# A change to a kernel

A Trainium2 kernel in Tile for eight cores. Each change is traced through the code before it is run; then its result is given, and at the end why.

## The inputs

From the reference program:

~~~python
kernel_name = 'mk_adj_resnorm_d1_adj_r2_b74223'
_drawn_inputs = setup_float32
def setup_float32(seed: int=0):
    np.random.seed(seed)
    _w = jnp.asarray
    def _rec_inputs():
        import jax
        import jax.numpy as jnp
        _gk = jax.random.key(0)
        x = -0.000125 + 0.9999 * jax.random.normal(jax.random.fold_in(_gk, 1), (16, 512, 512), jnp.float32)
        _a = jax.random.bernoulli(jax.random.fold_in(_gk, 2), 0.0078125, (16, 512, 512))
        _a = jnp.logical_or(_a, jnp.swapaxes(_a, -1, -2))
        _a = jnp.logical_or(_a, jnp.eye(512, dtype=bool))
        _af = _a.astype(jnp.float32)
        _af = _af * jax.random.uniform(jax.random.fold_in(_gk, 3), (16, 512, 512), jnp.float32, 0.05, 0.999994)
        adj = _af
        return (x, adj)
    x, adj = _rec_inputs()
    def _L0_gnn_setup():
        import jax, jax.numpy as jnp
        import numpy as np
        B, N, H, E = (64, 256, 512, 4)
        BN_EPS = 1e-05
        key = jax.random.key(0)
        ks = jax.random.split(key, 6)
        x = jax.random.normal(ks[0], (B, N, H), dtype=jnp.float32)
        adj = jax.random.uniform(ks[1], (B, N, N), dtype=jnp.float32)
        stdv = 1.0 / np.sqrt(H)
        expert_w = jax.random.uniform(ks[2], (E, H, H), minval=-stdv, maxval=stdv, dtype=jnp.float32)
        r_std = 1.0 / np.sqrt(H)
        router_w = jax.random.uniform(ks[3], (H, E), minval=-r_std, maxval=r_std, dtype=jnp.float32)
        router_b = jax.random.uniform(ks[4], (E,), minval=-r_std, maxval=r_std, dtype=jnp.float32)
        bn_gamma = jnp.ones((E, H), dtype=jnp.float32)
        bn_beta = jnp.zeros((E, H), dtype=jnp.float32)
        return {'x': x, 'adj': adj, 'router_w': router_w, 'router_b': router_b, 'expert_w': expert_w, 'bn_gamma': bn_gamma, 'bn_beta': bn_beta}
    _L0_gnn_all = _L0_gnn_setup()
    _L0_gnn_in = {k: v for k, v in _L0_gnn_all.items() if k in ('router_w', 'router_b', 'expert_w', 'bn_gamma', 'bn_beta')}
    del _L0_gnn_all
    return {'x': x, 'adj': adj, 'L0_gnn_router_w': _L0_gnn_in['router_w'], 'L0_gnn_router_b': _L0_gnn_in['router_b'], 'L0_gnn_expert_w': _L0_gnn_in['expert_w'], 'L0_gnn_bn_gamma': _L0_gnn_in['bn_gamma'], 'L0_gnn_bn_beta': _L0_gnn_in['bn_beta']}
def setup_float32(seed=0):
    import zlib
    import numpy as np
    out = dict(_drawn_inputs(seed))
    spreads = {'L0_gnn_bn_gamma': (1.0, 0.2), 'L0_gnn_bn_beta': (0.0, 0.1)}
    factors = {}
    for name, (base, spread) in spreads.items():
        noise = np.random.default_rng([zlib.crc32(name.encode()), seed]).standard_normal(out[name].shape)
        drawn = base * np.exp(spread * noise) if base else spread * noise
        out[name] = jnp.asarray(drawn.astype(out[name].dtype))
    for name, factor in factors.items():
        out[name] = (out[name] * factor).astype(out[name].dtype)
    return out
def setup_inputs():
    return {k: jnp.asarray(v).astype(jnp.bfloat16) for k, v in setup_float32(0).items()}
~~~

## The kernel

This version passes the check below.

~~~python
import contextlib
import numpy as np
from concourse import bass, mybir
from concourse.libnrt import PhysicalAddress, get_dma_mask_from_physical, logical_to_physical_core_id
BF = mybir.dt.bfloat16
F32 = mybir.dt.float32
U32 = mybir.dt.uint32
AF = mybir.ActivationFunctionType
ALU = mybir.AluOpType
AX = mybir.AxisListType
ET = mybir.EngineType
EPS = 1e-5
MSGS = [(0, 0, 1), (0, 1, 1), (0, 2, 1), (0, 3, 1), (1, 0, 2), (1, 2, 2)]
NMSG = len(MSGS)
NEAR, FAR = (1, 4, 5), (2, 3, 6, 7)
SEMS = [(0, (r,)) for r in NEAR + FAR] + [(1, NEAR)] + [(1, (r,)) for r in FAR] + [(i, g) for i in range(2, NMSG) for g in (NEAR, FAR)]
NSEM = 3 + len(SEMS)
SPLIT = ((0, 0), (0, 1))
WARM = (512, 512, 512, 256)
LAST = ((0, 192), (192, 384), (384, 512))
ROWS = 7 + len(LAST)
ACT_KC = 3
SUB_KC = (0, 1, 2)
def _sem(i, r):
    return 3 + next(k for k, (m, g) in enumerate(SEMS) if m == i and r in g)
def input_shard_spec():
    s = (("core_a", "core_b", "hbm"), None, None)
    return {"x": s, "adj": s}
def _consts():
    c = np.zeros((128, 160), np.float32)
    c[:, 0:128] = np.eye(128, dtype=np.float32)
    for p in range(128):
        row = min(p % ROWS, 7)
        for j in range(2):
            c[p, 128 + j * 4 + row % 4] = 1.0
        c[p, 144] = row // 4
        c[p, 145:149] = range(4)
    return c
def kernel(tc, ins, outs):
    nc = tc.nc
    out = outs[0]
    x_d, adj_d = ins["x"], ins["adj"]
    rw_d, rb_d = ins["L0_gnn_router_w"], ins["L0_gnn_router_b"]
    w_d, gam_d, bet_d = ins["L0_gnn_expert_w"], ins["L0_gnn_bn_gamma"], ins["L0_gnn_bn_beta"]
    cst_d = nc.inline_tensor(_consts(), name="gnn_consts")
    out_v = out.rearrange("b (p t) k -> p b t k", t=4)
    x_v = x_d.rearrange("b (p t) h -> b p t h", t=4)
    adj_v = adj_d.rearrange("b (p t) m -> b p t m", t=4)
    w_v = w_d.rearrange("e (c p) k -> p e c k", p=128)
    with contextlib.ExitStack() as es:
        sb = es.enter_context(tc.sbuf_pool(name="sb", bufs=1))
        ps_mm = es.enter_context(tc.psum_pool(name="psmm", bufs=6))
        ps_s = es.enter_context(tc.psum_pool(name="pss", bufs=2))
        def T(shape, dt, name):
            return sb.tile(shape, dt, name=name)
        adj = [T([128, 4, 512], BF, f"adj{b}") for b in range(2)]
        x = [T([128, 4, 512], BF, f"x{b}") for b in range(2)]
        adjT = [T([128, 4, 512], BF, f"adjT{b}") for b in range(2)]
        PT = [T([128, 4, 512], BF, f"PT{b}") for b in range(2)]
        W = [T([128, 4, 512], BF, f"W{b}") for b in range(2)]
        oT = [T([128, 4, 512], BF, "oT0")]
        yT = [T([128, 4, 512], BF, f"yT{b}") for b in range(2)]
        yo = [T([128, n, 512], BF, f"yo{i}") for i, (_, _, n) in enumerate(MSGS)]
        rx = [[T([128, n, 512], BF, f"rx{r}_{i}") for i, (_, _, n) in enumerate(MSGS)] for r in range(1, 8)]
        cst = T([128, 160], F32, "cst")
        ident = cst[:, 0:128]
        identb = T([128, 128], BF, "identb")
        onesb = T([128, 512], BF, "onesb")
        ones = T([128, 128], F32, "ones")
        eps = T([128, 1], F32, "eps")
        warm = T([128, 1], F32, "warm")
        rw = T([128, 4, 4], BF, "rw")
        rwf = T([128, 4, 4], F32, "rwf")
        prod = [T([128, 5, 4], F32, f"prod{b}") for b in range(2)]
        rb = T([1, 4], BF, "rb")
        gb = T([128, 2, 4, 4], BF, "gb")
        gbs = T([128, 2, 2, 4, 4], F32, "gbs")
        gbT = T([128, 2, 2, 4], F32, "gbT")
        s8 = [T([128, 8], F32, f"s8_{b}") for b in range(2)]
        mx8 = [T([128, 8], F32, f"mx8_{b}") for b in range(2)]
        idx8 = [T([128, 8], U32, f"idx8_{b}") for b in range(2)]
        idf = T([128, 2], F32, "idf")
        idd = T([ROWS, 1], F32, "idd")
        oh = T([128, 2, 4], F32, "oh")
        pts = [T([128, 4], F32, f"pts{b}") for b in range(2)]
        ptb = [T([128, 4, 2], BF, f"ptb{b}") for b in range(2)]
        st1 = T([128, ROWS], F32, "st1")
        st2 = T([128, ROWS], F32, "st2")
        pay0 = T([ROWS, 1], F32, "pay0")
        pay1 = T([ROWS, 128], F32, "pay1")
        pay2 = T([ROWS, 128], F32, "pay2")
        recv0 = T([8 * ROWS, 1], F32, "recv0")
        recv1 = T([8 * ROWS, 128], F32, "recv1")
        recv2 = T([8 * ROWS, 128], F32, "recv2")
        sel = T([8 * ROWS, 2, 4], BF, "sel")
        sels = T([8 * ROWS, 2, 4], F32, "sels")
        cnt = T([128, 2], F32, "cnt")
        rc = T([128, 2], F32, "rc")
        mean = T([128, 2, 4], F32, "mean")
        m2 = T([128, 2, 4], F32, "m2")
        rs = T([128, 2, 4], F32, "rs")
        betb = T([128, 2, 4], BF, "betb")
        nbeta = T([128, 2, 4], F32, "nbeta")
        junk = T([128, 512], BF, "junk")
        oG = [T([128, 4, 512], BF, f"oG{b}") for b in range(2)]
        nmg = T([128, 2, 4], F32, "nmg")
        shared = [recv0[:], recv1[:], recv2[:]] + [t[:] for r in rx for t in r]
        with tc.collective(replica_groups=[list(range(8))], shared_outs=shared, sems=NSEM + 1) as cc:
            with tc.manual_schedule(engines={ET.PE, ET.DVE, ET.Activation}):
                for t in range(4):
                    nc.sync.dma_start(out=adj[0][:, t:t + 1, :], in_=adj_v[0, :, t:t + 1, :])
                for s0, ns in ((0, 1), (1, 1), (2, 2)):
                    nc.sync.dma_start(out=x[0][:, s0:s0 + ns, :], in_=x_v[0, :, s0:s0 + ns, :])
                nc.sync.dma_start(out=rb[:], in_=rb_d[:].unsqueeze(0))
                nc.sync.dma_start(out=rw[:], in_=rw_d.rearrange("(c p) e -> p c e", p=128))
                nc.sync.dma_start(out=adj[1][:], in_=adj_v[1])
                nc.sync.dma_start(out=x[1][:], in_=x_v[1])
                for g, src in enumerate((gam_d, bet_d)):
                    nc.sync.dma_start(out=gb[:, g, :, :], in_=src.rearrange("e (c p) -> p e c", p=128))
                nc.gpsimd.memset(identb[:], 0.0)
                nc.gpsimd.affine_select(out=identb[:], in_=identb[:], compare_op=ALU.not_equal, fill=1.0, base=0, pattern=[[-1, 128]], channel_multiplier=1)
                nc.gpsimd.dma_start(out=cst[:], in_=cst_d[:, :])
                nc.vector.memset(onesb[:], 1.0)
                nc.vector.memset(eps[:], EPS)
                nc.vector.memset(ones[:], 1.0)
                nc.vector.memset(st1[:, 8:ROWS], 0.0)
                for b in range(2):
                    nc.vector.memset(s8[b][:], -3.0e38)
                    nc.vector.memset(prod[b][:, 4, :], 0.0)
                nc.scalar.activation(warm[:], eps[:], AF.Abs_reciprocal_sqrt)
                wps = ps_s.tile([128, 512], F32, name="wps", tag="s")
                for n in WARM:
                    nc.tensor.matmul(wps[:, 0:n], lhsT=onesb[:, 0:128], rhs=onesb[:, 0:n], start=True, stop=True)
                def transposes(b):
                    for t in range(4):
                        pt = ps_mm.tile([128, 4, 128], BF, name="pt", tag="mm")
                        for s in range(4):
                            nc.tensor.transpose(pt[:, s, :], adj[b][:, t, s:512:4], identb[:])
                        if b == 1 and t == 0:
                            route(0)
                        if t % 2 == 1:
                            nc.vector.tensor_copy(adjT[b][:, :, t * 128:(t + 1) * 128], pt[:])
                        else:
                            nc.scalar.copy(adjT[b][:, :, t * 128:(t + 1) * 128], pt[:])
                def colsum(b):
                    cs = ps_s.tile([128, 4], F32, name="cs", tag="s")
                    for hc in range(4):
                        for s in range(4):
                            nc.tensor.matmul(cs[:, hc:hc + 1], lhsT=x[b][:, s, hc * 128:(hc + 1) * 128], rhs=onesb[:, 0:1], start=(s == 0), stop=(s == 3))
                    nc.vector.tensor_tensor(prod[b][:, 0:4, :], rwf[:], cs[:].unsqueeze(2).broadcast_to([128, 4, 4]), op=ALU.mult)
                def route(b):
                    sc = ps_s.tile([128, 20], F32, name="sc", tag="s")
                    nc.tensor.matmul(sc[:], lhsT=ones[:], rhs=prod[b][:].rearrange("p c e -> p (c e)"), start=True, stop=True)
                    nc.vector.tensor_reduce(s8[b][:, 0:4], sc[:].rearrange("p (c e) -> p e c", c=5), axis=AX.X, op=ALU.add)
                    nc.vector.max(mx8[b][:], s8[b][:])
                    nc.vector.max_index(idx8[b][:], mx8[b][:], s8[b][:])
                    e = nc.sync.value_load(idx8[b][0:1, 0:1], min_val=0, max_val=3)
                    nc.sync.dma_start(out=W[b][:], in_=w_v[:, bass.ds(e, 1), :, :].rearrange("p o c k -> p (o c) k"))
                    nc.vector.tensor_copy(idf[:, b:b + 1], idx8[b][:, 0:1])
                def pmm(b, ps, hc, s):
                    nc.tensor.matmul(ps[:], lhsT=x[b][:, s, hc * 128:(hc + 1) * 128], rhs=adjT[b][:, s, :], start=(s == 0), stop=(s == 3))
                def evac_p(b, hc, ps):
                    if hc % 2 == 0:
                        nc.vector.tensor_scalar(PT[b][:, hc, :], ps[:], 1.0, 0.0, op0=ALU.mult, op1=ALU.add, accum_out=pts[b][:, hc:hc + 1])
                    else:
                        nc.scalar.activation(PT[b][:, hc, :], ps[:], AF.Identity, accum_out=pts[b][:, hc:hc + 1])
                def split_sums(b):
                    nc.vector.tensor_copy(ptb[b][:, :, 0], pts[b][:])
                    nc.vector.tensor_tensor(ptb[b][:, :, 1], pts[b][:], ptb[b][:, :, 0], op=ALU.subtract)
                def out_sums(b):
                    sm = ps_s.tile([128, 4, 2], F32, name="sm", tag="s")
                    for kc in range(4):
                        for hc in range(4):
                            nc.tensor.matmul(sm[:, kc, :], lhsT=W[b][:, hc, kc * 128:(kc + 1) * 128], rhs=ptb[b][:, hc, :], start=(hc == 0), stop=(hc == 3))
                    nc.vector.tensor_reduce(st1[:, 4 * b:4 * b + 4], sm[:], axis=AX.X, op=ALU.add)
                def square(ps, row, n0, n1):
                    nc.scalar.activation(junk[:, n0:n1], ps[:], AF.Square, accum_out=st2[:, row:row + 1])
                def omm(b, kc, n0, n1, row=None, sq=True):
                    row = 4 * b + kc if row is None else row
                    ps = ps_mm.tile([128, n1 - n0], F32, name="mm", tag="mm")
                    for hc in range(4):
                        nc.tensor.matmul(ps[:], lhsT=W[b][:, hc, kc * 128:(kc + 1) * 128], rhs=PT[b][:, hc, n0:n1], start=(hc == 0), stop=(hc == 3))
                    if sq:
                        square(ps, row, n0, n1)
                    return ps
                def centred(b, kc, n0, n1, src, eng=None):
                    (eng or nc.vector).tensor_scalar(oG[b][:, kc, n0:n1], src[:], mean[:, b, kc:kc + 1], gbT[:, 0, b, kc:kc + 1], op0=ALU.subtract, op1=ALU.mult)
                transposes(0)
                nc.vector.tensor_scalar(rwf[:], rw[:], 1.0 / 512.0, None, op0=ALU.mult)
                for b in range(2):
                    nc.vector.tensor_copy(prod[b][0:1, 4, :], rb[:])
                p0 = [ps_mm.tile([128, 512], F32, name="mm", tag="mm") for _ in range(4)]
                for n0 in (0, 256):
                    for s in range(2):
                        for hc in range(4):
                            nc.tensor.matmul(p0[hc][:, n0:n0 + 256], lhsT=x[0][:, s, hc * 128:(hc + 1) * 128], rhs=adjT[0][:, s, n0:n0 + 256], start=(s == 0 and n0 == 0), stop=False)
                for hc in range(4):
                    for s in range(2, 4):
                        pmm(0, p0[hc], hc, s)
                    if hc == 1:
                        colsum(0)
                    if hc == 2:
                        transposes(1)
                    evac_p(0, hc, p0[hc])
                colsum(1)
                for hc in range(4):
                    ps = ps_mm.tile([128, 512], F32, name="mm", tag="mm")
                    for s in range(4):
                        pmm(1, ps, hc, s)
                    if hc == 0:
                        route(1)
                    evac_p(1, hc, ps)
                nc.vector.tensor_tensor(oh[:], cst[:, 145:149].unsqueeze(1).broadcast_to([128, 2, 4]), idf[:].unsqueeze(2).broadcast_to([128, 2, 4]), op=ALU.is_equal)
                nc.vector.tensor_tensor(idd[:], idf[0:ROWS, 1:2], idf[0:ROWS, 0:1], op=ALU.subtract)
                nc.vector.scalar_tensor_tensor(pay0[:], idd[:], cst[0:ROWS, 144:145], idf[0:ROWS, 0:1], op0=ALU.mult, op1=ALU.add)
                inc = cc.remote_dma_broadcast_einops(recv0[:], pay0[:], remote_sem=cc.sems[0], local_sem=cc.sems[NSEM], repeat="R p c -> S (R p) c")
                cc.wait_inc(cc.sems[0], inc, acquire=[recv0[:]])
                for g in range(2):
                    nc.vector.tensor_tensor(gbs[:, g], gb[:, g].unsqueeze(1).broadcast_to([128, 2, 4, 4]), oh[:].unsqueeze(3).broadcast_to([128, 2, 4, 4]), op=ALU.mult)
                    nc.vector.tensor_reduce(gbT[:, g, :, :], gbs[:, g].rearrange("p j e c -> p j c e"), axis=AX.X, op=ALU.add)
                split_sums(1)
                def raw(kc):
                    ps = omm(0, kc, 0, 512, sq=False)
                    nc.vector.tensor_scalar(oT[0][:, kc, :], ps[:], 1.0, 0.0, op0=ALU.mult, op1=ALU.add, accum_out=st1[:, kc:kc + 1])
                    square(ps, kc, 0, 512)
                raw(0)
                nc.vector.scalar_tensor_tensor(sel[:], idf[0:8 * ROWS, :].unsqueeze(2).broadcast_to([8 * ROWS, 2, 4]), recv0[:], cst[0:8 * ROWS, 128:136].rearrange("p (j w) -> p j w", j=2), op0=ALU.is_equal, op1=ALU.mult)
                raw(1)
                nc.vector.tensor_copy(betb[:], gbT[:, 1, :, :])
                nc.vector.tensor_scalar(nbeta[:], gbT[:, 1, :, :], -1.0, None, op0=ALU.mult)
                raw(2)
                cps = ps_s.tile([128, 2], F32, name="cps", tag="s")
                nc.tensor.matmul(cps[:], lhsT=onesb[0:8 * ROWS, 0:128], rhs=sel[:, :, 0], start=True, stop=True)
                nc.vector.tensor_scalar(cnt[:], cps[:], 512.0, 1.0, op0=ALU.mult, op1=ALU.max)
                nc.vector.reciprocal(rc[:], cnt[:])
                nc.vector.tensor_tensor(sels[:], sel[:], rc[0:8 * ROWS, :].unsqueeze(2).broadcast_to([8 * ROWS, 2, 4]), op=ALU.mult)
                out_sums(1)
                raw(3)
                late = [(1, 0, 0, 512, omm(1, 0, 0, 512))]
                tp = ps_s.tile([ROWS, 128], F32, name="tp", tag="s")
                nc.tensor.transpose(tp[:], st1[:], ident)
                nc.vector.tensor_copy(pay1[:], tp[:])
                inc = cc.remote_dma_broadcast_einops(recv1[:], pay1[:], remote_sem=cc.sems[1], local_sem=cc.sems[NSEM], repeat="R p c -> S (R p) c")
                cc.wait_inc(cc.sems[1], inc, acquire=[recv1[:]])
                late.append((1, 1, 0, 512, omm(1, 1, 0, 512)))
                o12 = omm(1, 2, 0, 512)
                q1 = ps_s.tile([128, 2, 4], F32, name="q1", tag="s")
                nc.tensor.matmul(q1[:].rearrange("p j w -> p (j w)"), lhsT=recv1[:], rhs=sels[:].rearrange("p j w -> p (j w)"), start=True, stop=True)
                nc.vector.tensor_copy(mean[:], q1[:])
                nc.vector.scalar_tensor_tensor(m2[:], mean[:], -1.0, mean[:], op0=ALU.mult, op1=ALU.mult)
                nc.vector.scalar_tensor_tensor(nmg[:], mean[:], -1.0, gbT[:, 0, :, :], op0=ALU.mult, op1=ALU.mult)
                centred(0, 2, 0, 256, oT[0][:, 2, 0:256], nc.gpsimd)
                for a in late:
                    centred(*a)
                o13 = [omm(1, 3, n0, n1, 7 + i) for i, (n0, n1) in enumerate(LAST)]
                tiles = [(b, t) for b in range(2) for t in range(4)]
                z = {}
                def halves(ap):
                    return [ap.rearrange("p (c k) -> p c k", c=4)[:, 0:4:3, :], ap[:, 128:384].rearrange("p (c k) -> p c k", c=2)]
                def z_start(bt):
                    xt = x[bt[0]][:, bt[1], :]
                    if bt in SPLIT:
                        z[bt] = [ps_mm.tile([128, 2, 128], F32, name="mm", tag="mm") for _ in range(2)]
                        for zt, xh in zip(z[bt], halves(xt)):
                            nc.tensor.matmul(zt[:], lhsT=identb[:], rhs=xh, start=True, stop=False)
                    else:
                        z[bt] = [ps_mm.tile([128, 512], F32, name="mm", tag="mm")]
                        nc.tensor.matmul(z[bt][0][:], lhsT=identb[:], rhs=xt, start=True, stop=False)
                    for kc in SUB_KC:
                        nc.tensor.matmul(zs(bt, kc), lhsT=betb[:, bt[0], kc:kc + 1].broadcast_to([128, 128]), rhs=identb[:], start=False, stop=False)
                def zs(bt, kc):
                    if len(z[bt]) == 2:
                        return z[bt][kc in (1, 2)][:, kc // 2, :]
                    return z[bt][0][:, kc * 128:(kc + 1) * 128]
                tp2 = ps_s.tile([ROWS, 128], F32, name="tp2", tag="s")
                nc.tensor.transpose(tp2[:], st2[:], ident)
                z_start(tiles[0])
                nc.scalar.copy(pay2[:], tp2[:])
                inc = cc.remote_dma_broadcast_einops(recv2[:], pay2[:], remote_sem=cc.sems[2], local_sem=cc.sems[NSEM], repeat="R p c -> S (R p) c")
                cc.wait_inc(cc.sems[2], inc, acquire=[recv2[:]])
                cc.wait_inc(cc.sems[NSEM], 3 * nc.gpsimd.remote_dma_broadcast_local_sem_inc, acquire_for_writing=[pay0[:], pay1[:], pay2[:]], block_collective=True)
                for kc in (0, 3, 1):
                    centred(0, kc, 0, 512, oT[0][:, kc, :])
                centred(0, 2, 256, 512, oT[0][:, 2, 256:512])
                def centred_act(b, kc, n0, n1, src):
                    nc.scalar.activation(oG[b][:, kc, n0:n1], src[:], AF.Identity, bias=nmg[:, b, kc:kc + 1], scale=gbT[:, 0, b, kc:kc + 1])
                for (n0, n1), ps in zip(LAST, o13):
                    centred_act(1, 3, n0, n1, ps)
                q2 = ps_s.tile([128, 2, 4], F32, name="q2", tag="s")
                nc.tensor.matmul(q2[:].rearrange("p j w -> p (j w)"), lhsT=ident, rhs=m2[:].rearrange("p j w -> p (j w)"), start=True, stop=False)
                nc.tensor.matmul(q2[:].rearrange("p j w -> p (j w)"), lhsT=recv2[:], rhs=sels[:].rearrange("p j w -> p (j w)"), start=False, stop=True)
                nc.scalar.activation(rs[:], q2[:], AF.Abs_reciprocal_sqrt, bias=eps[:])
                z_start(tiles[1])
                z_start(tiles[2])
                def relu(b, n0, n1, kcs, eng=None):
                    for kc in kcs:
                        if kc == ACT_KC:
                            nc.scalar.activation(yT[b][:, kc, n0:n1], oG[b][:, kc, n0:n1], AF.Relu, bias=gbT[:, 1, b, kc:kc + 1], scale=rs[:, b, kc:kc + 1])
                        else:
                            (eng or nc.vector).tensor_scalar(yT[b][:, kc, n0:n1], oG[b][:, kc, n0:n1], rs[:, b, kc:kc + 1], nbeta[:, b, kc:kc + 1], op0=ALU.mult, op1=ALU.max)
                sm_ = {bt: [T([128, k], F32, f"{n}{bt[0]}{bt[1]}") for n, k in (("bs", 12), ("mv", 2), ("r", 1), ("nm", 1))] for bt in tiles}
                def tile_mm(bt):
                    b, t = bt
                    n = len(z[bt])
                    last = (3, 2) if n == 2 else (2,)
                    for kc in (0, 3, 1, 2):
                        nc.tensor.matmul(zs(bt, kc), lhsT=yT[b][:, kc, t * 128:(t + 1) * 128], rhs=identb[:], start=False, stop=(kc in last))
                def more(k):
                    z_start(tiles[k])
                def stats_part(bt, h):
                    bs = sm_[bt][0]
                    zt = z[bt][h]
                    nc.vector.bn_stats(bs[:, 6 * h:6 * h + 6], zt[:].rearrange("p c k -> p (c k)") if bt in SPLIT else zt[:])
                def stats_end(bt):
                    bs, mv, r_, nm = sm_[bt]
                    nc.vector.bn_aggr(mv[:], bs[:, 0:6 * len(z[bt])])
                    nc.scalar.activation(r_[:], mv[:, 1:2], AF.Abs_reciprocal_sqrt, bias=eps[:])
                def tile_out(bt):
                    bs, mv, r_, nm = sm_[bt]
                    i, u = next((i, bt[1] - t0) for i, (b, t0, n) in enumerate(MSGS) if b == bt[0] and t0 <= bt[1] < t0 + n)
                    nc.vector.scalar_tensor_tensor(nm[:], mv[:, 0:1], -1.0, r_[:], op0=ALU.mult, op1=ALU.mult)
                    if len(z[bt]) == 2:
                        ya, yb = halves(yo[i][:, u, :])
                        za, zb = z[bt]
                        nc.scalar.activation(ya, za[:], AF.Identity, bias=nm[:], scale=r_[:])
                        nc.vector.tensor_scalar(yb, zb[:], mv[:, 0:1], r_[:], op0=ALU.subtract, op1=ALU.mult)
                    else:
                        nc.scalar.activation(yo[i][:, u, :], z[bt][0][:], AF.Identity, bias=nm[:], scale=r_[:])
                relu(0, 0, 128, (3, 0, 1, 2))
                relu(0, 128, 256, (2,), nc.gpsimd)
                relu(0, 256, 512, (2,), nc.gpsimd)
                tile_mm((0, 0))
                relu(0, 128, 256, (3,))
                centred_act(1, 2, 0, 512, o12)
                stats_part((0, 0), 0)
                stats_part((0, 0), 1)
                stats_end((0, 0))
                relu(0, 128, 256, (0, 1))
                tile_mm((0, 1))
                tile_out((0, 0))
                relu(0, 256, 512, (3,))
                stats_part((0, 1), 0)
                stats_part((0, 1), 1)
                stats_end((0, 1))
                relu(0, 256, 512, (0, 1))
                tile_out((0, 1))
                z_start(tiles[3])
                tile_mm((0, 2))
                tile_mm((0, 3))
                z_start(tiles[4])
                z_start(tiles[5])
                stats_part((0, 2), 0)
                stats_end((0, 2))
                relu(1, 0, 512, (0,))
                tile_out((0, 2))
                z_start(tiles[6])
                stats_part((0, 3), 0)
                stats_end((0, 3))
                relu(1, 0, 512, (3, 1))
                tile_out((0, 3))
                z_start(tiles[7])
                relu(1, 0, 512, (2,))
                for t in range(4):
                    tile_mm((1, t))
                stats_part((1, 0), 0)
                stats_end((1, 0))
                for t in range(1, 4):
                    stats_part((1, t), 0)
                    stats_end((1, t))
                    tile_out((1, t - 1))
                tile_out((1, 3))
            def store(r, i, src, eng=nc.sync):
                b, t0, nt = MSGS[i]
                eng.dma_start(out=out_v[:, 2 * r + b, t0:t0 + nt, :], in_=src[:])
            for arm in tc.SwitchCoreId([ET.Pool, ET.SP]):
                rank = arm.logical % 8
                base = arm.logical - rank
                if rank == 0:
                    count = {r: get_dma_mask_from_physical(logical_to_physical_core_id(base + r, arm.node_id_4), arm.pa.phys).bit_count()
                             for r in range(1, 8)}
                    store(0, 0, yo[0])
                    for k, (i, group) in enumerate(SEMS):
                        eng = nc.gpsimd if group[0] in NEAR and (i, group[0]) != (0, 1) else nc.sync
                        if i > 0 and group == NEAR:
                            store(0, i, yo[i], nc.gpsimd)
                        cc.wait_inc(cc.sems[3 + k], sum(count[r] for r in group), acquire=[rx[r - 1][i][:] for r in group])
                        for r in group:
                            store(r, i, rx[r - 1][i], eng)
                else:
                    d = PhysicalAddress.from_phys(logical_to_physical_core_id(base, arm.node_id_4), node_id=arm.node_id_4)
                    mask = get_dma_mask_from_physical(arm.pa.phys, d.phys)
                    for i in range(NMSG):
                        cc.remote_dma(rx[rank - 1][i][:], yo[i][:], remote_sem=cc.sems[_sem(i, rank)],
                                      pid=d.pnc, routing_id=d.rid, dma_engine_mask=mask)
~~~

## The check

Each version is built for the chip and then run in the instruction-level simulator with its race detector on. The run must end, and the outputs must be finite and agree with the reference within bounds. A version can fail by a data race, a semaphore race, a deadlock, NaN or inf, wrong values, a read of memory that it has not written, or a refusal by the build. The simulator fills memory that was never written with NaN and refuses most reads of bytes that still belong to an earlier tile. Tile gives a tile its slot at its first write; tiles of one tag take their slots in the order in which the code first writes them, while other ready work may be reordered; a deadlock over slots is found when the kernel is built.

## Change 1, to the kernel above

~~~diff
--- before.py
+++ after.py
@@ -12,17 +12,20 @@
 EPS = 1e-5
 MSGS = [(0, 0, 1), (0, 1, 1), (0, 2, 1), (0, 3, 1), (1, 0, 2), (1, 2, 2)]
 NMSG = len(MSGS)
+PAIRS = ((1,), (2, 3), (4, 5), (6, 7))
 NEAR, FAR = (1, 4, 5), (2, 3, 6, 7)
-SEMS = [(0, (r,)) for r in NEAR + FAR] + [(1, NEAR)] + [(1, (r,)) for r in FAR] + [(i, g) for i in range(2, NMSG) for g in (NEAR, FAR)]
-NSEM = 3 + len(SEMS)
+SEMS = [(0, (r,)) for r in (1, 2, 4, 3, 5, 6, 7)] + [(1, NEAR), (1, (2, 3)), (1, (6, 7))] + [(i, g) for i in range(2, NMSG) for g in (NEAR, FAR)]
+NSEM = 1 + len(SEMS)
 SPLIT = ((0, 0), (0, 1))
 WARM = (512, 512, 512, 256)
 LAST = ((0, 192), (192, 384), (384, 512))
 ROWS = 7 + len(LAST)
 ACT_KC = 3
 SUB_KC = (0, 1, 2)
+def _slot(k):
+    return k if k < 2 else k + 1
 def _sem(i, r):
-    return 3 + next(k for k, (m, g) in enumerate(SEMS) if m == i and r in g)
+    return _slot(next(k for k, (m, g) in enumerate(SEMS) if m == i and r in g))
 def input_shard_spec():
     s = (("core_a", "core_b", "hbm"), None, None)
     return {"x": s, "adj": s}
@@ -60,8 +63,8 @@
         W = [T([128, 4, 512], BF, f"W{b}") for b in range(2)]
         oT = [T([128, 4, 512], BF, "oT0")]
         yT = [T([128, 4, 512], BF, f"yT{b}") for b in range(2)]
-        yo = [T([128, n, 512], BF, f"yo{i}") for i, (_, _, n) in enumerate(MSGS)]
-        rx = [[T([128, n, 512], BF, f"rx{r}_{i}") for i, (_, _, n) in enumerate(MSGS)] for r in range(1, 8)]
+        yo = [T([128, 4, 512], BF, f"yo{b}") for b in range(2)]
+        rx = {p: [T([128, len(p), n, 512], BF, f"rx{p[0]}_{i}") for i, (_, _, n) in enumerate(MSGS)] for p in PAIRS}
         cst = T([128, 160], F32, "cst")
         ident = cst[:, 0:128]
         identb = T([128, 128], BF, "identb")
@@ -104,7 +107,7 @@
         junk = T([128, 512], BF, "junk")
         oG = [T([128, 4, 512], BF, f"oG{b}") for b in range(2)]
         nmg = T([128, 2, 4], F32, "nmg")
-        shared = [recv0[:], recv1[:], recv2[:]] + [t[:] for r in rx for t in r]
+        shared = [recv0[:], recv1[:], recv2[:]] + [t[:] for p in PAIRS for t in rx[p]]
         with tc.collective(replica_groups=[list(range(8))], shared_outs=shared, sems=NSEM + 1) as cc:
             with tc.manual_schedule(engines={ET.PE, ET.DVE, ET.Activation}):
                 for t in range(4):
@@ -117,9 +120,9 @@
                 nc.sync.dma_start(out=x[1][:], in_=x_v[1])
                 for g, src in enumerate((gam_d, bet_d)):
                     nc.sync.dma_start(out=gb[:, g, :, :], in_=src.rearrange("e (c p) -> p e c", p=128))
+                nc.sync.dma_start(out=cst[:], in_=cst_d[:, :])
                 nc.gpsimd.memset(identb[:], 0.0)
                 nc.gpsimd.affine_select(out=identb[:], in_=identb[:], compare_op=ALU.not_equal, fill=1.0, base=0, pattern=[[-1, 128]], channel_multiplier=1)
-                nc.gpsimd.dma_start(out=cst[:], in_=cst_d[:, :])
                 nc.vector.memset(onesb[:], 1.0)
                 nc.vector.memset(eps[:], EPS)
                 nc.vector.memset(ones[:], 1.0)
@@ -317,15 +320,15 @@
                     nc.scalar.activation(r_[:], mv[:, 1:2], AF.Abs_reciprocal_sqrt, bias=eps[:])
                 def tile_out(bt):
                     bs, mv, r_, nm = sm_[bt]
-                    i, u = next((i, bt[1] - t0) for i, (b, t0, n) in enumerate(MSGS) if b == bt[0] and t0 <= bt[1] < t0 + n)
+                    y = yo[bt[0]][:, bt[1], :]
                     nc.vector.scalar_tensor_tensor(nm[:], mv[:, 0:1], -1.0, r_[:], op0=ALU.mult, op1=ALU.mult)
                     if len(z[bt]) == 2:
-                        ya, yb = halves(yo[i][:, u, :])
+                        ya, yb = halves(y)
                         za, zb = z[bt]
                         nc.scalar.activation(ya, za[:], AF.Identity, bias=nm[:], scale=r_[:])
                         nc.vector.tensor_scalar(yb, zb[:], mv[:, 0:1], r_[:], op0=ALU.subtract, op1=ALU.mult)
                     else:
-                        nc.scalar.activation(yo[i][:, u, :], z[bt][0][:], AF.Identity, bias=nm[:], scale=r_[:])
+                        nc.scalar.activation(y, z[bt][0][:], AF.Identity, bias=nm[:], scale=r_[:])
                 relu(0, 0, 128, (3, 0, 1, 2))
                 relu(0, 128, 256, (2,), nc.gpsimd)
                 relu(0, 256, 512, (2,), nc.gpsimd)
@@ -369,26 +372,47 @@
                     stats_end((1, t))
                     tile_out((1, t - 1))
                 tile_out((1, 3))
-            def store(r, i, src, eng=nc.sync):
+            def rows(b, t0, nt):
+                return yo[b][:, t0:t0 + nt, :]
+            def own(b, t0, nt, eng=nc.sync):
+                eng.dma_start(out=out_v[:, b, t0:t0 + nt, :], in_=rows(b, t0, nt))
+            def landed(i, r):
+                p = next(p for p in PAIRS if r in p)
+                return rx[p][i][:, p.index(r)]
+            def store(i, r, eng=nc.sync):
                 b, t0, nt = MSGS[i]
-                eng.dma_start(out=out_v[:, 2 * r + b, t0:t0 + nt, :], in_=src[:])
+                eng.dma_start(out=out_v[:, 2 * r + b, t0:t0 + nt, :], in_=landed(i, r))
+            def store_pair(i, p):
+                b, t0, nt = MSGS[i]
+                nc.sync.dma_start(out=out_v[:, 2 * p[0] + b:2 * p[-1] + b + 1:2, t0:t0 + nt, :], in_=rx[p][i][:])
             for arm in tc.SwitchCoreId([ET.Pool, ET.SP]):
                 rank = arm.logical % 8
                 base = arm.logical - rank
                 if rank == 0:
                     count = {r: get_dma_mask_from_physical(logical_to_physical_core_id(base + r, arm.node_id_4), arm.pa.phys).bit_count()
                              for r in range(1, 8)}
-                    store(0, 0, yo[0])
-                    for k, (i, group) in enumerate(SEMS):
-                        eng = nc.gpsimd if group[0] in NEAR and (i, group[0]) != (0, 1) else nc.sync
-                        if i > 0 and group == NEAR:
-                            store(0, i, yo[i], nc.gpsimd)
-                        cc.wait_inc(cc.sems[3 + k], sum(count[r] for r in group), acquire=[rx[r - 1][i][:] for r in group])
-                        for r in group:
-                            store(r, i, rx[r - 1][i], eng)
+                    def await_(i, group):
+                        k = SEMS.index((i, group))
+                        cc.wait_inc(cc.sems[_slot(k)], sum(count[r] for r in group), acquire=[landed(i, r) for r in group])
+                    own(0, 0, 1)
+                    for i, group in SEMS[:7]:
+                        await_(i, group)
+                        store(i, group[0], nc.gpsimd if group[0] in (4, 5) else nc.sync)
+                        if group == (5,):
+                            own(0, 1, 1, nc.gpsimd)
+                    for i, group in SEMS[7:]:
+                        await_(i, group)
+                        if group == NEAR and i == 2:
+                            own(0, 2, 2)
+                        elif group == NEAR and i == 4:
+                            own(1, 0, 4)
+                        for p in PAIRS:
+                            if p[0] in group:
+                                store_pair(i, p)
                 else:
                     d = PhysicalAddress.from_phys(logical_to_physical_core_id(base, arm.node_id_4), node_id=arm.node_id_4)
                     mask = get_dma_mask_from_physical(arm.pa.phys, d.phys)
                     for i in range(NMSG):
-                        cc.remote_dma(rx[rank - 1][i][:], yo[i][:], remote_sem=cc.sems[_sem(i, rank)],
-                                      pid=d.pnc, routing_id=d.rid, dma_engine_mask=mask)
+                        cc.remote_dma(landed(i, rank), rows(*MSGS[i]), remote_sem=cc.sems[_sem(i, rank)],
+                                      local_sem=cc.sems[NSEM], pid=d.pnc, routing_id=d.rid, dma_engine_mask=mask)
+                    cc.wait_inc(cc.sems[NSEM], NMSG * mask.bit_count(), acquire_for_writing=[t[:] for t in yo], block_collective=True)
~~~

### Trace

1. Hunks in the diff's order.
   - Constants: adds `PAIRS`; `SEMS` is reordered and regrouped; `NSEM = 1 + len(SEMS)`; `_slot` maps list positions to semaphores.
   - `yo` becomes two `[128,4,512]` tiles; `rx` becomes a dict per pair, `[128,len(p),n,512]`.
   - `shared` lists the new `rx`.
   - The load of `cst` moves from the gpsimd queue to the end of the sync loads.
   - `tile_out` writes `yo[b][:, t, :]`.
   - Tail: `rows`, `own`, `landed`, `store`, `store_pair`; new wait order on rank 0; senders get `local_sem=cc.sems[NSEM]` and a closing wait.

2. Semaphore numbering. Positions 0 to 6 of `SEMS` are message 0 from ranks 1,2,4,3,5,6,7. Positions 7, 8, 9 are message 1 from NEAR, (2,3), (6,7). Positions 10 to 17 are messages 2 to 5, NEAR and FAR each. The length is 18, so `NSEM` = 19 and `sems=20` gives indices 0 to 19. `_slot` sends 0→0, 1→1, 2→3, 17→18. Slot 2 is skipped and 19 is the local one. Nothing is out of range, and no two messages share a slot. Slots 0 and 1, however, also carry the broadcasts into `recv0` and `recv1`.

3. Can rank 1's message 0 on `sems[0]` meet rank 0's first wait, `cc.wait_inc(cc.sems[0], inc, acquire=[recv0[:]])`? Or rank 2's on `sems[1]` the wait for `recv1`?
   - Rank 1 writes `yo[0]` row 0 only through `relu`, which takes `rs`. `rs` comes from `q2`, whose second matmul has `lhsT=recv2[:]`. `recv2` is complete only when rank 0's `pay2` has landed too.
   - On rank 0, `pay2` is copied from `tp2`, a PE transpose.
   - PE is in `manual_schedule`, and `q1`, with `lhsT=recv1[:], rhs=sels[:]`, stands before `tp2`. `sels` comes from `sel`, which reads `recv0`.
   - The Trainium skill's TensorE page says that matmuls start and complete in program order, and a PE transpose is a matmul. So `tp2` follows `q1`, which follows both acquiring waits on rank 0.
   - The chain is: rank 0's waits on slots 0 and 1, `q1`, `tp2`, `pay2`, `recv2` on rank 1 or 2, `rs`, `yo`, then the new increment. It holds through data and PE order, without relying on how the Pool work is scheduled.

4. Would the same chain have covered slot 2? No: rank 0's wait for `recv2` has nothing after it that another rank needs before sending. `_slot` never returns 2, so that case does not arise. Slots 3 to 18 carry messages only.

5. The second waits on slots 0 and 1. The first took the whole `inc` from eight broadcasters. The second asks for `count[1]` or `count[2]` more through `wait_inc`, which takes an increment. `_sem(0,1)` = 0 and `_sem(0,2)` = 1 match `_slot(SEMS.index(...))` on the receiver.

6. Grouped counts. For (1,(2,3)) at position 8, slot 9, the sum is `count[2]+count[3]`. Senders 2 and 3 both find that entry through `r in g`. (1,(6,7)) gives slot 10. (5,FAR) gives slot 18 with four senders. Every wait asks for the full sum of its senders, so no partial total can release it. Each sender's `mask` and rank 0's `count` use the same pair of physical cores in the same argument order.

7. Local semaphore on the senders. Does the new wait mix with the broadcasts' local increments? `cc.wait_inc(cc.sems[NSEM], 3 * ...)` stands earlier, takes all three broadcast totals and has `block_collective=True`. The six `remote_dma` calls come later in the arm. The wait asks for `NMSG * mask.bit_count()`, one per participating engine per message, the unit that the remote side uses. The code of `remote_dma` is not printed, so that local unit cannot be confirmed; nothing printed contradicts it. Rank 0 sends no message and has no such wait.

8. `yo` merged. Message 0 now reads row 0 of a tile whose other rows are also written. Is there a write after a read? All eight `tile_out` calls precede the arms in the code, each row has one write and is never rewritten. `rows(0,0,1)` to `rows(0,3,1)`, `rows(1,0,2)` and `rows(1,2,2)` cover rows 0 to 3 of both batches. In the split path, `halves(y)` receives `[128,512]` as before. Coarser tracking could only add delay.

9. `rx` halves. `landed(0,2)` is `rx[(2,3)][0][:, 0]`, shape `[128,1,512]`, and `landed(0,3)` is index 1. Rank 3 may write its half while rank 0 stores rank 2's half; these are different bytes. `store_pair(1,(2,3))` reads both halves only after the joint wait. For i ≥ 2, NEAR contains whole pairs (1,) and (4,5), and FAR contains (2,3) and (6,7). Each `store_pair` therefore follows a wait that acquired all of its members. Shapes of source and target for `remote_dma` agree: `[128,n,512]`.

10. Output coverage. Message 0: trips for 1,2,4,3,5,6,7 each store one row. `store_pair` for (2,3) addresses `4+b:7+b:2`, batches 4+b and 6+b; for (6,7), 12+b and 14+b; for (1,), `2+b:3+b:2`, one batch. The maximum is 15 of 16. Both sides are `[128,len(p),nt,512]`, with partitions in dim 0 and a contiguous last dim. Rank 0's own rows: `own(0,0,1)`, `own(0,1,1)` after group (5,), `own(0,2,2)` at i=2, `own(1,0,4)` at i=4. All 32 batch-and-row slots are written once.

11. Can the waits block each other? Rank 0 waits in one fixed order, but senders send without waiting on rank 0 inside the arms. Their final wait depends only on their own transfers. No cycle appears.

12. `cst` on sync: fp32 from an fp32 inline tensor, so no cast, which HWDGE could not do. It stands before the `value_load` and before the first reader, `oh`; Tile adds the wait. Space: `yo` is 8 KiB per partition before and after, `rx` 56 KiB before and after.

13. Weighing. The riskiest new access is the reuse of slots 0 and 1, closed by `q1` standing before `tp2` on PE and by `rs` needing `recv2`. The remaining doubt is the unprinted unit of `local_sem` and how the builder treats a reused collective semaphore. No failure follows from the printed lines; the forecast is that the version passes.

Verdict before the run: it passes the check (chance of passing: 83 in 100).

### Result

The version passed the check.

## Why change 1 passed

A near version failed with a semaphore race:

~~~text
concourse.bass_interp.WorkerRaceCondition: Worker process crashed during simulation: 1 (exit code 1)
Worker 1 raised bass_rust.SemaphoreRace: SP (I-20900) waits for semaphore $104 collective_3_88 >= 16, which can be met by core 1 (I-864) (incremented it to 16) and also by core 1 (I-874) (incremented it to 96): on hardware the wait may pass after either.
~~~

From that version to this one (the hunks that bear on the fault; 5 others are left out):

~~~diff
--- before.py
+++ after.py
@@ -13,7 +13,8 @@
 MSGS = [(0, 0, 1), (0, 1, 1), (0, 2, 1), (0, 3, 1), (1, 0, 2), (1, 2, 2)]
 NMSG = len(MSGS)
+PAIRS = ((1,), (2, 3), (4, 5), (6, 7))
 NEAR, FAR = (1, 4, 5), (2, 3, 6, 7)
-SEMS = [(0, (r,)) for r in NEAR + FAR] + [(1, NEAR)] + [(1, (r,)) for r in FAR] + [(i, g) for i in range(2, NMSG) for g in (NEAR, FAR)]
-NSEM = 10
+SEMS = [(0, (r,)) for r in (1, 2, 4, 3, 5, 6, 7)] + [(1, NEAR), (1, (2, 3)), (1, (6, 7))] + [(i, g) for i in range(2, NMSG) for g in (NEAR, FAR)]
+NSEM = 1 + len(SEMS)
 SPLIT = ((0, 0), (0, 1))
 WARM = (512, 512, 512, 256)
@@ -22,6 +23,8 @@
 ACT_KC = 3
 SUB_KC = (0, 1, 2)
+def _slot(k):
+    return k if k < 2 else k + 1
 def _sem(i, r):
-    return 2 + r
+    return _slot(next(k for k, (m, g) in enumerate(SEMS) if m == i and r in g))
 def input_shard_spec():
     s = (("core_a", "core_b", "hbm"), None, None)
@@ -379,18 +392,27 @@
                     count = {r: get_dma_mask_from_physical(logical_to_physical_core_id(base + r, arm.node_id_4), arm.pa.phys).bit_count()
                              for r in range(1, 8)}
-                    store(0, 0, yo[0])
-                    for k, (i, group) in enumerate(SEMS):
-                        eng = nc.gpsimd if group[0] in NEAR and (i, group[0]) != (0, 1) else nc.sync
-                        if i > 0 and group == NEAR:
-                            store(0, i, yo[i], nc.gpsimd)
-                        for r in group:
-                            cc.wait_inc(cc.sems[_sem(i, r)], count[r], acquire=[rx[r - 1][i][:]])
-                        for r in group:
-                            store(r, i, rx[r - 1][i], eng)
+                    def await_(i, group):
+                        k = SEMS.index((i, group))
+                        cc.wait_inc(cc.sems[_slot(k)], sum(count[r] for r in group), acquire=[landed(i, r) for r in group])
+                    own(0, 0, 1)
+                    for i, group in SEMS[:7]:
+                        await_(i, group)
+                        store(i, group[0], nc.gpsimd if group[0] in (4, 5) else nc.sync)
+                        if group == (5,):
+                            own(0, 1, 1, nc.gpsimd)
+                    for i, group in SEMS[7:]:
+                        await_(i, group)
+                        if group == NEAR and i == 2:
+                            own(0, 2, 2)
+                        elif group == NEAR and i == 4:
+                            own(1, 0, 4)
+                        for p in PAIRS:
+                            if p[0] in group:
+                                store_pair(i, p)
                 else:
                     d = PhysicalAddress.from_phys(logical_to_physical_core_id(base, arm.node_id_4), node_id=arm.node_id_4)
                     mask = get_dma_mask_from_physical(arm.pa.phys, d.phys)
                     for i in range(NMSG):
-                        cc.remote_dma(rx[rank - 1][i][:], yo[i][:], remote_sem=cc.sems[_sem(i, rank)],
+                        cc.remote_dma(landed(i, rank), rows(*MSGS[i]), remote_sem=cc.sems[_sem(i, rank)],
                                       local_sem=cc.sems[NSEM], pid=d.pnc, routing_id=d.rid, dma_engine_mask=mask)
-                        cc.wait_inc(cc.sems[NSEM], mask.bit_count(), acquire_for_writing=[yo[i][:]], block_collective=True)
+                    cc.wait_inc(cc.sems[NSEM], NMSG * mask.bit_count(), acquire_for_writing=[t[:] for t in yo], block_collective=True)
~~~

The easiest place to break is several messages counted on one semaphore. In this version `return _slot(next(k for k, (m, g) in enumerate(SEMS) if m == i and r in g))` gives each entry of `SEMS` its own count, and where a group shares one, the wait asks for `sum(count[r] for r in group)`, so no partial total releases it.

The near version has `return 2 + r`: all six messages from rank 1 count on `cc.sems[3]`, and rank 0 waits `count[r]` for each message. The message shows the result: a wait for 16 that core 1's I-864 meets at 16 and its I-874 at 96, which is six times 16. The sender's local wait there holds only its own next send; nothing orders that send's increment after rank 0's wait or after the increments that the wait counted. The rule is that an increment that a wait did not count may not also satisfy it, unless it is ordered after the wait or after the increments that the wait counted.

Slots 0 and 1 are still used twice here, first for `recv0` and `recv1`. That is ordered: rank 0's `q1` reads `recv1[:]` and `sels`, which comes from `recv0`. On PE `tp2` follows `q1`, `pay2` is copied from `tp2`, and every sender needs `recv2` for `rs` before its `yo`. `_slot` skips slot 2, where no such chain exists.

On a chip. No chip run of this version is shown, and a pass in the simulator leaves that open.

The trace in hindsight. The forecast was right. Steps 2 and 6 (one slot per entry, full group sums) and step 3 (reuse of slots 0 and 1) decide it.

Step 8's "each row has one write" is false for rows 0 and 1 of batch 0: in the split path ScalarE writes `ya` and VectorE writes `yb`. No byte is written twice, so its conclusion stands.

Step 10 is false: "All 32 batch-and-row slots are written once"; `out_v` takes 16 batches of 4 rows, so 64. The coverage itself holds.

Step 11 is false: "Rank 0 waits in one fixed order"; `wait_inc` executes nothing by default, and the stores wait, on two queues, `nc.sync` and `nc.gpsimd`. Its finding of no cycle stands.

Step 7 rested on the unprinted unit of `local_sem`, and step 13 on the treatment of a reused semaphore; the pass settles both for the checker.

To carry over. When messages are regrouped onto semaphores across cores, check for every wait whether a later send on the same semaphore is ordered after it, for instance by data the receiver must first produce, or after the increments that it counted; in the near version the sender's wait on its own local semaphore did neither.
